# A change to a kernel

A Trainium2 kernel in raw Bass. Each change is traced through the code before it is run; then its result is given, and at the end why.

## The inputs

The reference program's inputs, by name, type and shape:

~~~text
x: float32 [1250, 1024]
src: int32 [20000]
dst: int32 [20000]
L0_gnn_W: float32 [4, 1024, 256]
L0_gnn_a_l: float32 [4, 256]
L0_gnn_a_r: float32 [4, 256]
L0_ffn_rail_maker: float32 [4, 64, 16, 16]
L0_ffn_rail_up_proj: float32 [4, 64, 64, 16]
L0_ffn_w_cproj: float32 [1024, 16384]
L1_gnn_W: float32 [1024, 1024]
L1_gnn_b: float32 [1024]
L1_ffn_w1s: float32 [1024, 256]
L1_ffn_w2s: float32 [1024, 256]
L1_ffn_w3s: float32 [256, 1024]
L1_ffn_W1: float32 [8, 1024, 256]
L1_ffn_W2: float32 [8, 1024, 256]
L1_ffn_W3: float32 [8, 256, 1024]
L1_ffn_Wg: float32 [1024, 8]
~~~

## The kernel

This version passes the check below. Parts that the changes do not touch are left out, as marked.

~~~python
from contextlib import ExitStack
import concourse.bass as bass
from concourse import mybir
F32 = mybir.dt.float32
F32R = mybir.dt.float32r
F16 = mybir.dt.float16
I32 = mybir.dt.int32
U16 = mybir.dt.uint16
ALU = mybir.AluOpType
ACT = mybir.ActivationFunctionType
AX = mybir.AxisListType
NODES = 1250
# ... lines 13 to 15 left out
P = 125
TILES = NODES // P
# ... lines 18 to 22 left out
BANK = 512
# ... lines 24 to 30 left out
SLOTS = (NODES - EXPERTS) // SLOT + EXPERTS
# ... lines 32 to 34 left out
class Core:
# ... lines 36 to 38 left out
    def sb(self, name, shape, dt):
        return self.ctx.enter_context(self.nc.sbuf_tensor(f"{self.stage}_{name}", shape, dt))
    def ps(self, name, shape):
        return self.ctx.enter_context(self.nc.psum_tensor(f"{self.stage}_{name}", shape, F32))
    def sem(self, name):
        semaphore = self.nc.alloc_semaphore(f"{self.stage}_{name}")
        self.spent.append(semaphore)
        return semaphore
def recycle(nc):
# ... lines 48 to 59 stand in the diff
            pool.wait_ge(ident_zero, 1)
# ... lines 61 to 67 stand in the diff
        src_f, dst_f = c.sb("src_f", [P, 2 * CHUNKS], F32), c.sb("dst_f", [P, 2 * CHUNKS], F32)
        iota_i = c.sb("iota_i", [P, NODES], I32)
        iota_h = c.sb("iota_h", [P, NODES], F16)
# ... lines 71 to 77 stand in the diff
        ends_all = c.sb("ends_all", [P, 2 * GROUPS], F32)
        tile_start_i, tile_start = c.sb("tile_start_i", [1, TILES, GROUPS], I32), c.sb("tile_start", [1, TILES, GROUPS], F32)
        group_up_i, group_up = c.sb("group_up_i", [1, TILES, GROUPS], I32), c.sb("group_up", [1, TILES, GROUPS], F32)
        group_down_i, group_down = c.sb("group_down_i", [1, TILES, GROUPS], I32), c.sb("group_down", [1, TILES, GROUPS], F32)
        before_i, before = c.sb("before_i", [1, TILES, TILES], I32), c.sb("before", [1, TILES, TILES], F32)
        reach_hi = c.sb("reach_hi", [1, TILES, GROUPS], F32)
        reach_lo = c.sb("reach_lo", [1, TILES, GROUPS], F32)
        meets = c.sb("meets", [1, TILES, GROUPS], F32)
        up_val, down_val = c.sb("up_val", [1, TILES, GROUPS], F32), c.sb("down_val", [1, TILES, GROUPS], F32)
        low, low1, high = c.sb("low", [1, TILES], F32), c.sb("low1", [1, TILES], F32), c.sb("high", [1, TILES], F32)
        last, width = c.sb("last", [1, TILES], F32), c.sb("width", [1, TILES], F32)
# ... lines 89 to 102 stand in the diff
        def load_bounds(eng, t):
            first = eng.value_load(bounds[0:1, 0, bass.ds(t, 1)], min_val=0, max_val=GROUPS - 1)
            groups = eng.value_load(bounds[0:1, 1, bass.ds(t, 1)], min_val=1, max_val=GROUPS)
            done = eng.value_load(bounds[0:1, 2, bass.ds(t, 1)], min_val=0, max_val=CHUNKS * TILES)
            return first, groups, done
        with nc.Block() as block:
            @block.sync
# ... lines 110 to 122 stand in the diff
                sp.wait_ge(u_stored, 16 * (TILES + 1))
                sp.wait_ge(tu_stored, 16 * (TILES + 1))
            @block.gpsimd
            def _(pool):
                nc.gpsimd.iota(iota_i[:], [[1, NODES]], base=0, channel_multiplier=0).then_inc(iotas, 1)
                nc.gpsimd.iota(tile_start_i[:], [[P, TILES], [0, GROUPS]], base=0, channel_multiplier=0).then_inc(iotas, 1)
                nc.gpsimd.iota(group_up_i[:], [[0, TILES], [1, GROUPS]], base=1, channel_multiplier=0).then_inc(iotas, 1)
                nc.gpsimd.iota(group_down_i[:], [[0, TILES], [-1, GROUPS]], base=GROUPS - 1, channel_multiplier=0).then_inc(iotas, 1)
                nc.gpsimd.iota(before_i[:], [[-1, TILES], [1, TILES]], base=0, channel_multiplier=0).then_inc(iotas, 1)
# ... lines 132 to 142 stand in the diff
                nc.vector.tensor_copy(src_f[:, 0:CHUNKS], src_i[:]).then_inc(floats, 1)
                nc.vector.tensor_copy(dst_f[:, 0:CHUNKS], dst_i[:]).then_inc(floats, 1)
                dve.wait_ge(floats, 2)
                by_group = dst_f[:, 0:CHUNKS].rearrange("p (g c) -> p g c", c=GROUP)
                nc.vector.tensor_reduce(ends[:, 0:GROUPS], by_group, AX.X, ALU.max).then_inc(ends_mine, 1)
                nc.vector.tensor_reduce(ends[:, GROUPS:2 * GROUPS], by_group, AX.X, ALU.min).then_inc(floats, 1)
                dve.wait_ge(floats, 3)
                nc.vector.tensor_scalar(ends[:, GROUPS:2 * GROUPS], ends[:, GROUPS:2 * GROUPS], -1.0, None,
                                        ALU.mult).then_inc(ends_mine, 1)
                dve.wait_ge(iotas, 6)
                nc.vector.tensor_copy(iota_h[:], iota_i[:])
# ... lines 154 to 189 left out
                with dve.Fori(0, TILES) as t:
                    first, groups, done = load_bounds(dve, t)
                    with dve.Fori(0, groups) as g:
                        for k in range(GROUP):
                            dve.wait_ge(hot_used, done + g * GROUP + (k + 1))
                            nc.vector.tensor_scalar(hot_src[k][:], iota_h[:], src_f[:, bass.ds((first + g) * GROUP + k, 1)], None,
                                                    ALU.is_equal)
                            nc.vector.tensor_scalar(hot_dst[k][:], iota_h[:, bass.ds(t * P, P)],
                                                    dst_f[:, bass.ds((first + g) * GROUP + k, 1)], None,
                                                    ALU.is_equal).then_inc(hot_ready, 1)
                    dve.wait_ge(x_in, 16)
                    row_stats(nc, stat_parts, X, t)
            @block.tensor
# ... lines 203 to 239 stand in the diff
    return st
def layer_stats(nc, stage, stat_parts, mean_var, rstd):
    with ExitStack() as ctx:
        c = Core(nc, ctx, stage)
# ... lines 244 to 246 left out
        with nc.Block() as block:
            @block.vector
            def _(dve):
                nc.vector.memset(eps[:], EPS)
                for t in range(TILES):
                    st = nc.vector.bn_aggr(mean_var[:, t, :], stat_parts[:, t, :, :])
                st.then_inc(stats_in, 1)
                dve.wait_ge(std_in, 1)
                nc.vector.reciprocal(rstd[:], std[:]).then_inc(done, 1)
                dve.wait_ge(done, 1)
            @block.scalar
            def _(act):
                act.wait_ge(stats_in, 1)
                nc.scalar.activation(std[:], mean_var[:, :, 1], ACT.Sqrt, bias=eps[:]).then_inc(std_in, 1)
def by_twos(eng, step):
    with eng.Fori(0, TILES // 2 - 1) as i:
# ... lines 263 to 266 left out
def by_twos_after_first(eng, first, step):
    first()
    with eng.Fori(1, TILES // 2 - 1) as i:
# ... lines 270 to 274 left out
def node_linear(nc, kind, X, mean_var, rstd, ident, w, out_hi, out_lo, extra):
    LANDS = 4
    PIECES = KT
    with ExitStack() as ctx:
        c = Core(nc, ctx, kind)
        w_land = [c.sb(f"w_land{k}", [128, 2, BANK], F32) for k in range(LANDS)]
        w_part = {n: c.sb(f"w_{n}", [128, KT, DIM], F32R) for n in ("hi", "lo")}
        xn = [c.sb(f"xn{k}", [P, DIM], F32) for k in range(2)]
        xt = [{n: c.sb(f"xt_{n}{k}", [128, KT, P], F32R) for n in ("hi", "lo")} for k in range(2)]
        z = [{n: c.sb(f"z_{n}{k}", [P, DIM], F32R) for n in ("hi", "lo")} for k in range(2)]
        rows = c.sb("rows", [P, 2, DIM], F32)
        mixed = c.sb("mixed", [P, 2, DIM], F32)
        ps_x = [c.ps(f"ps_x{h}", [128, 4, 128]) for h in range(2)]
        ps_z = [c.ps(f"ps_z{k}", [P, 2 * BANK]) for k in range(2)]
# ... lines 289 to 291 left out
        xn_set, turned, xt_hi_set, xt_lo_set = c.sem("xn_set"), c.sem("xt_turned"), c.sem("xt_hi_set"), c.sem("xt_lo_set")
# ... lines 293 to 298 left out
        def piece_of(tensor, q):
            half, k = q // 4, 2 * (q % 4)
            return tensor[:, k:k + 2, half * BANK:(half + 1) * BANK]
        def split_low(eng, q):
            eng.wait_ge(w_hi_set, q + 1)
            eng.tensor_tensor(piece_of(w_part["lo"], q), w_land[q % LANDS][:], piece_of(w_part["hi"], q).bitcast(F32),
                              ALU.subtract).then_inc(w_lo_set[q % 2], 1)
        with nc.Block() as block:
            @block.sync
            def _(sp):
# ... lines 309 to 313 left out
                for n, row in enumerate(row_list):
# ... lines 315 to 329 left out
            def _(pool):
                for q in range(0, PIECES, 2):
                    split_low(nc.gpsimd, q)
            @block.scalar
            def _(act):
                def split_high(q):
                    act.wait_ge(w_in[q % LANDS], 16 * (q // LANDS + 1))
                    nc.scalar.copy(piece_of(w_part["hi"], q), w_land[q % LANDS][:]).then_inc(w_hi_set, 1)
                def x_hi(t, b):
                    act.wait_ge(turned, t + 1)
                    act.wait_ge(z_sum, 2 * t + 2)
                    for h in range(2):
                        cp = nc.scalar.copy(xt[b]["hi"][:, 4 * h:4 * h + 4, :], ps_x[h][:, :, 0:P])
                    cp.then_inc(xt_hi_set, 1)
# ... lines 344 to 348 left out
                def step(i, b, last):
# ... lines 350 to 353 left out
                    for half in range(2):
                        cols = slice(half * BANK, (half + 1) * BANK)
                        if kind == "attention":
                            act.wait_ge(z_sum, 2 * t + half + 1 + 4)
                            nc.scalar.copy(z[b]["hi"][:, cols], ps_z[b][:, cols]).then_inc(z_hi_set, 1)
# ... lines 359 to 365 left out
            def _(dve):
# ... lines 367 to 373 left out
                        sub = nc.vector.tensor_tensor(xt[b]["lo"][:, 4 * h:4 * h + 4, :], ps_x[h][:, :, 0:P],
                                                      xt[b]["hi"][:, 4 * h:4 * h + 4, :].bitcast(F32), ALU.subtract)
# ... lines 376 to 383 left out
                def step(i, b, last):
# ... lines 385 to 387 left out
                    if not (isinstance(i, int) and i == TILES // 2 - 1):
                        dve.wait_ge(turned, t + 1)
                        normalise(t + 2, b)
                    dve.wait_ge(z_stored[b], 32 * i + 32)
                    for half in range(2):
                        cols = slice(half * BANK, (half + 1) * BANK)
# ... lines 394 to 402 left out
                            nc.vector.tensor_tensor(z[b]["lo"][:, cols], ps_z[b][:, cols],
                                                    z[b]["hi"][:, cols].bitcast(F32), ALU.subtract).then_inc(z_lo_set, 1)
# ... lines 405 to 410 left out
                            nc.vector.scalar_tensor_tensor(z[b]["lo"][:, cols], mixed[:, 0, cols], extra[1][:, bass.ds(t, 1)],
                                                           z[b]["hi"][:, cols].bitcast(F32), ALU.mult,
                                                           ALU.subtract).then_inc(z_lo_set, 1)
# ... lines 414 to 420 left out
            def _(pe):
                pe.sem_inc(z_sum, 4)
                def turn(t, b):
                    pe.wait_ge(xn_set, t + 1)
                    for k in range(KT):
                        mm = nc.tensor.transpose(ps_x[k // 4][:, k % 4, 0:P], xn[b][:, k * 128:(k + 1) * 128],
                                                 ident[0:P, 0:P])
                    mm.then_inc(turned, 1)
                turn(0, 0)
                def step(i, b, last):
                    t = 2 * i + b
                    at_start = isinstance(t, int) and t == 0
                    pe.wait_ge(xt_lo_set, t + 1)
                    if not last:
                        turn(t + 1, 1 - b)
                    for half in range(2):
                        pe.wait_ge(z_lo_set, 2 * t + half + 1)
                        cols = slice(half * BANK, (half + 1) * BANK)
                        for k in range(KT):
# ... lines 440 to 442 left out
                            for n, (l, r) in enumerate(SPLIT):
# ... lines 444 to 450 left out
def attention(nc, X, ident, counts, counts_t, z_hi, z_lo, el, er, dis, stat_parts):
# ... lines 452 to 457 left out
    with ExitStack() as ctx:
        c = Core(nc, ctx, "att")
        ct = c.sb("ct", [P, TILES, NODES], U16)
        row_a, row_b = c.sb("row_a", [P, HEADS, NODES], F32), c.sb("row_b", [P, HEADS, NODES], F32)
        zh = [{n: c.sb(f"zh_{n}{k}", [P, TILES, ZW], F32R) for n in ("hi", "lo")} for k in range(2)]
# ... lines 463 to 469 left out
        pool_tick, sync_tick, max_out = c.sem("pool_tick"), c.sem("sync_tick"), c.sem("max_out")
# ... lines 471 to 476 left out
        with ExitStack() as inner:
            ci = Core(nc, inner, "rows")
            cnt = [ci.sb(f"cnt{k}", [P, NODES], U16) for k in range(2)]
            no_edge = [ci.sb(f"no_edge{k}", [P, NODES], F32) for k in range(2)]
            junk = ci.sb("junk", [P, HEADS, NODES], mybir.dt.bfloat16)
            ps_row = [ci.ps(f"ps_row{k}", [128, 3, BANK]) for k in range(2)]
            with nc.Block() as block:
                @block.sync
                def _(sp):
                    for b in range(2):
                        sp.dma_start(cnt[b][:], counts[b * P:(b + 1) * P, :]).then_inc(cnt_in[b], 16)
                    sp.dma_start(ct[:], counts_t.rearrange("(t p) d -> p t d", p=P)).then_inc(ct_in, 16)
                    for b in range(2):
                        for n, d in (("hi", z_hi), ("lo", z_lo)):
                            sp.wait_ge(ones_set, 1)
                            sp.dma_start(zh[b][n][:, :, 0:HEAD_F].bitcast(F32),
                                         d.rearrange("(t p) (h f) -> p h t f", p=P, h=HEADS)[:, b]).then_inc(z_in[b], 16)
                    with sp.Fori(0, TILES // 2 - 1) as i:
                        for b in range(2):
                            sp.wait_ge(edgeless, 2 * i + b + 1)
                            sp.sem_inc(sync_tick, 1)
                            sp.dma_start(cnt[b][:], counts[bass.ds(i * (2 * P) + (b + 2) * P, P), :]).then_inc(cnt_in[b], 16)
                @block.gpsimd
                def _(pool):
                    for b in range(2):
                        for n, c0, value in (("hi", HEAD_F, 1.0), ("hi", HEAD_F + 1, 0.0), ("lo", HEAD_F, 0.0),
                                             ("lo", HEAD_F + 1, 0.0)):
                            ms = nc.gpsimd.memset(zh[b][n][:, :, c0:c0 + 1].bitcast(F32), value)
                    ms.then_inc(ones_set, 1)
                @block.vector
                def _(dve):
# ... lines 508 to 510 left out
                    with dve.Fori(0, TILES // 2) as i:
# ... lines 512 to 534 left out
                def _(act):
                    def take_rows(n, row, h):
                        act.wait_ge(rows_turned, n + 1)
                        for a, w in ((0, 4), (4, 4), (8, TILES - 8)):
                            cp = nc.scalar.copy(row[:, h, a * P:(a + w) * P], ps_row[n % 2][0:P, a // 4, 0:w * P])
                        cp.then_inc(rows_set, 1)
# ... lines 541 to 544 left out
                    with act.Fori(0, TILES // 2) as i:
# ... lines 546 to 556 left out
                def _(pe):
                    def spread(n, col, h):
                        if n >= 2:
                            pe.wait_ge(rows_set, n - 1)
                        for t in range(TILES):
                            mm = nc.tensor.transpose(ps_row[n % 2][:, t // 4, (t % 4) * P:(t % 4 + 1) * P],
                                                     col[:, t, h:h + 1].broadcast_to((P, 128)), ident[0:P, 0:P])
                        mm.then_inc(rows_turned, 1)
                    for h in range(HEADS):
                        spread(h, el, h)
                    pe.wait_ge(cols_set, 4)
                    for h in range(HEADS):
                        spread(HEADS + 2 * h, col_a, h)
                        spread(HEADS + 2 * h + 1, col_b, h)
        low, arg, wexp = [[c.sb(f"{n}{k}", [P, HALF], F32) for k in range(2)] for n in ("low", "arg", "wexp")]
        wt = [c.sb(f"wt{k}", [P, HALF], F32) for k in range(DEEP)]
        pt = [{n: c.sb(f"pt_{n}{k}", [P, HALF], F32R) for n in ("hi", "lo")} for k in range(DEEP)]
# ... lines 574 to 579 left out
        with nc.Block() as block:
            @block.sync
            def _(sp):
                with sp.Fori(0, 1) as i:
                    for b in range(2):
                        sp.wait_ge(taken, 2 * b + 3)
                        for n, d in (("hi", z_hi), ("lo", z_lo)):
                            sp.dma_start(zh[b][n][:, :, 0:HEAD_F].bitcast(F32),
                                         d.rearrange("(t p) (h f) -> p h t f", p=P, h=HEADS)[:, b + 2]).then_inc(z_in[b], 16)
                for b in range(2):
                    sp.wait_ge(z_in[b], 64)
            @block.gpsimd
            def _(pool):
                pool.sem_inc(pt_lo_set, DEEP)
                with pool.Fori(0, 2) as i:
                    for m in range(STEPS):
                        pool.wait_ge(pt_hi_set, i * STEPS + m + 1)
                        pool.sem_inc(pool_tick, 1)
                        nc.gpsimd.tensor_tensor(pt[m % DEEP]["lo"][:], wt[m % DEEP][:], pt[m % DEEP]["hi"][:].bitcast(F32),
                                                ALU.subtract).then_inc(pt_lo_set, 1)
# ... lines 600 to 651 left out
            def _(act):
                act.sem_inc(exp_set, 2)
                with act.Fori(0, 2) as i:
                    for m in range(STEPS + 2):
# ... lines 656 to 667 left out
                        if m >= 2:
# ... lines 669 to 671 left out
                            nc.scalar.copy(pt[k % DEEP]["hi"][:], wt[k % DEEP][:]).then_inc(pt_hi_set, 1)
            @block.tensor
            def _(pe):
                pe.sem_inc(used, DEEP)
                with pe.Fori(0, 2) as i:
                    for m, (b, half, s) in enumerate(body):
                        if half == 0 and s == 0:
                            pe.wait_ge(z_in[b], 32 * i + 32)
                        if s == 0:
                            pe.wait_ge(taken, i * 4 + m // TILES + 1)
                        pe.wait_ge(pt_lo_set, i * STEPS + m + 1 + DEEP)
                        for d in range(HALF_T):
                            for n, (l, r) in enumerate(SPLIT):
                                mm = nc.tensor.matmul(ps_o[:, d, 0:ZW], pt[m % DEEP][l][:, d * P:(d + 1) * P],
                                                      zh[b][r][:, s, :], start=(s == 0 and n == 0),
                                                      stop=(s == TILES - 1 and n == 2))
                        mm.then_inc(used, 1)
def rails(nc, X, mean_var, rstd, ident, maker, up, cproj, stat_parts):
# ... lines 690 to 692 left out
    with ExitStack() as ctx:
# ... lines 694 to 703 left out
        hid = [{n: c.sb(f"hid_{n}{k}", [128, HEADS, W], F32R) for n in ("hi", "lo")} for k in range(2)]
        w_land = [c.sb(f"w_land{k}", [128, DIM], F32) for k in range(2)]
        w = [{n: c.sb(f"w_{n}{k}", [128, K4, DIM], F32R) for n in ("hi", "lo")} for k in range(2)]
# ... lines 707 to 716 left out
        sync_tick, pool_tick = c.sem("sync_tick"), c.sem("pool_tick")
# ... lines 718 to 724 left out
        with nc.Block() as block:
# ... lines 726 to 751 left out
            def _(pool):
# ... lines 753 to 758 left out
                def hidden_hi(m, k):
                    pool.wait_ge(gelu_set, m + 2)
                    pool.wait_ge(acc_sum, 4 * m + 4)
                    pool.sem_inc(pool_tick, 1)
                    nc.gpsimd.tensor_copy(hid[k]["hi"][:], act_f[k][:]).then_inc(hid_hi_set, 1)
# ... lines 764 to 767 left out
                def body(s, b, last):
                    if not last:
                        pool.wait_ge(comb_in, 64 * s + 128)
                        pool.wait_ge(prep_sum, 4 * s + 4)
                        pool.sem_inc(pool_tick, 1)
# ... lines 773 to 778 left out
            def _(act):
                act.sem_inc(gelu_set, 1)
                def prep_round(s, g):
# ... lines 782 to 784 left out
                    nc.scalar.copy(tmp[g % 2][:, 0:n], ps_prep[g % 2][:, 0:n]).then_inc(prep_hi, 1)
                def w_round(s, k, b):
                    act.wait_ge(w_in[k % 2], 32 * s + (16 if k < 2 else 32))
                    nc.scalar.copy(w[b]["hi"][:, k, :], w_land[k % 2][:]).then_inc(w_hi_set, 1)
# ... lines 789 to 831 left out
                    nc.vector.tensor_tensor(w[b]["lo"][:, k, :], w_land[k % 2][:], w[b]["hi"][:, k, :].bitcast(F32),
                                            ALU.subtract).then_inc(w_lo_set, 1)
                def hidden_lo(m, k):
                    dve.wait_ge(hid_hi_set, m + 1)
                    nc.vector.tensor_tensor(hid[k]["lo"][:], act_f[k][:], hid[k]["hi"][:].bitcast(F32),
                                            ALU.subtract).then_inc(hid_lo_set, 1)
# ... lines 838 to 915 left out
def aggregate(nc, X, ident, counts, h_hi, h_lo, dis, stat_parts):
    with ExitStack() as ctx:
        c = Core(nc, ctx, "agg")
        cnt = c.sb("cnt", [P, TILES, NODES], U16)
        h = {n: c.sb(f"h_{n}", [P, TILES, DIM], F32R) for n in ("hi", "lo")}
        cf = [c.sb(f"cf{k}", [P, TILES, P], F32) for k in range(2)]
        cp = [{n: c.sb(f"c_{n}{k}", [P, TILES, P], F32R) for n in ("hi", "lo")} for k in range(2)]
# ... lines 923 to 926 left out
        with nc.Block() as block:
            @block.sync
            def _(sp):
                by_tile = counts.rearrange("(t p) s -> p t s", p=P)
                sp.dma_start(cnt[:, :, 0:2 * P], by_tile[:, :, 0:2 * P]).then_inc(cnt_in, 16)
                for t in range(TILES):
                    if t == TILES // 2:
                        sp.dma_start(cnt[:, :, 2 * P:NODES], by_tile[:, :, 2 * P:NODES]).then_inc(cnt_rest_in, 16)
                    for n, d in (("hi", h_hi), ("lo", h_lo)):
                        sp.dma_start(h[n][:, t, :].bitcast(F32), d[t * P:(t + 1) * P, :]).then_inc(h_in[t], 16)
            @block.vector
            def _(dve):
# ... lines 939 to 941 left out
                def matrix(j, b):
# ... lines 943 to 946 left out
                    nc.vector.tensor_tensor(cf[b][:, j, :], cf[b][:, j, :], ident[0:P, 0:P], ALU.add).then_inc(self_set, 1)
                    dve.wait_ge(hi_set, j + 1)
                    nc.vector.tensor_tensor(cp[b]["lo"][:], cf[b][:], cp[b]["hi"][:].bitcast(F32),
                                            ALU.subtract).then_inc(lo_set, 1)
# ... lines 951 to 968 left out
            def _(act):
                def step(i, b, last):
                    j = 2 * i + b
                    act.wait_ge(self_set, j + 1)
                    act.wait_ge(summed, 2 * j + 2)
                    nc.scalar.copy(cp[b]["hi"][:], cf[b][:]).then_inc(hi_set, 1)
                by_twos(act, step)
# ... lines 976 to 1013 left out
class Expert:
    def __init__(self, c, rows, weights):
        self.rows = rows
        self.x = [c.sb(f"x{k}", [rows, DIM], F32) for k in range(2)]
        self.xt = [{n: c.sb(f"xt_{n}{k}", [128, KT, rows], F32R) for n in ("hi", "lo")} for k in range(2)]
        self.w12 = [{n: c.sb(f"w12_{n}{k}", [128, KT, 2 * INTER], F32R) for n in ("hi", "lo")} for k in range(weights)]
        self.w3 = [{n: c.sb(f"w3_{n}{k}", [128, 2, DIM], F32R) for n in ("hi", "lo")} for k in range(weights)]
# ... lines 1021 to 1023 left out
        self.gt = {n: c.sb(f"gt_{n}", [128, 2, rows], F32R) for n in ("hi", "lo")}
# ... lines 1025 to 1029 left out
        self.turned = c.sem("turned")
# ... lines 1031 to 1044 left out
        self.pool_tick, self.sync_tick = c.sem("pool_tick"), c.sem("sync_tick")
# ... lines 1046 to 1051 left out
def shared_expert(nc, X, mean_var, rstd, ident, w1, w2, w3, wg, xn_out, logits):
    with ExitStack() as ctx:
# ... lines 1054 to 1056 left out
        wg_part = {n: c.sb(f"wg_{n}", [128, KT, EXPERTS], F32R) for n in ("hi", "lo")}
# ... lines 1058 to 1061 left out
        with nc.Block() as block:
            @block.sync
            def _(sp):
                sp.dma_start(wg_f[:], wg.rearrange("(k p) f -> p k f", p=128)).then_inc(wg_in, 16)
                for n, w in enumerate((w1, w2, w3)):
                    sp.dma_start(e.landed(n), w.rearrange("(k p) f -> p k f", p=128)).then_inc(e.land_in[n], 16)
                for b in range(2):
                    sp.sem_inc(x_stored[b], 16)
                def store(t, b):
                    sp.wait_ge(e.x_set, t + 1)
                    sp.sem_inc(e.sync_tick, 1)
                    sp.dma_start(xn_out[bass.ds(t * P, P), :], e.x[b][:]).then_inc(x_stored[b], 16)
                tiles_of(sp, TILES, lambda t, b, left: store(t, b))
                for b in range(2):
                    sp.wait_ge(x_stored[b], 16 * (TILES // 2 + 1))
            @block.scalar
            def _(act):
                act.wait_ge(wg_in, 16)
                nc.scalar.copy(wg_part["hi"][:], wg_f[:]).then_inc(wg_hi_set, 1)
                for n in range(3):
                    act.wait_ge(e.land_in[n], 16)
                    nc.scalar.copy(e.piece(0, "hi", n), e.landed(n)).then_inc(e.split_hi[n], 1)
                def x_hi(t, b):
                    act.wait_ge(e.turned, t + 1)
                    act.wait_ge(e.up_sum, t + 1)
                    for h in range(2):
                        cp = nc.scalar.copy(e.xt[b]["hi"][:, 4 * h:4 * h + 4, :], e.ps_x[h][:, :, 0:P])
                    cp.then_inc(e.xt_hi_set, 1)
# ... lines 1090 to 1096 left out
                def step(t, b, left):
                    act.wait_ge(e.g_turned, t + 1)
                    act.wait_ge(e.y_sum, t + 1)
                    nc.scalar.copy(e.gt["hi"][:], e.ps_g[:, :, 0:P]).then_inc(e.gt_hi_set, 1)
# ... lines 1101 to 1106 left out
            def _(dve):
                dve.sem_inc(e.gate_set, 2)
                dve.sem_inc(e.y_taken, 1)
                def normalise(t, b):
                    if not isinstance(t, int) or t >= 2:
                        dve.wait_ge(e.turned, t - 1)
# ... lines 1113 to 1118 left out
                        sub = nc.vector.tensor_tensor(e.xt[b]["lo"][:, 4 * h:4 * h + 4, :], e.ps_x[h][:, :, 0:P],
                                                      e.xt[b]["hi"][:, 4 * h:4 * h + 4, :].bitcast(F32), ALU.subtract)
# ... lines 1121 to 1133 left out
                nc.vector.tensor_tensor(wg_part["lo"][:], wg_f[:], wg_part["hi"][:].bitcast(F32),
                                        ALU.subtract).then_inc(wg_lo_set, 1)
# ... lines 1136 to 1139 left out
                    nc.vector.tensor_tensor(e.piece(0, "lo", n), e.landed(n), e.piece(0, "hi", n).bitcast(F32),
                                            ALU.subtract).then_inc(e.split_lo[n], 1)
# ... lines 1142 to 1145 left out
                    nc.vector.tensor_tensor(e.gt["lo"][:], e.ps_g[:, :, 0:P], e.gt["hi"][:].bitcast(F32),
                                            ALU.subtract).then_inc(e.gt_lo_set, 1)
# ... lines 1148 to 1157 left out
            def _(pe):
                pe.sem_inc(e.up_sum, 2)
                pe.sem_inc(e.y_sum, 1)
                def turn(t, b):
                    pe.wait_ge(e.x_set, t + 1)
                    if not isinstance(t, int) or t >= 1:
                        pe.wait_ge(e.xt_lo_set, t)
                    for k in range(KT):
                        mm = nc.tensor.transpose(e.ps_x[k // 4][:, k % 4, 0:P], e.x[b][:, k * 128:(k + 1) * 128],
                                                 ident[0:P, 0:P])
                    mm.then_inc(e.turned, 1)
# ... lines 1169 to 1215 left out
def route(nc, logits, ident, tokens_d, tokens, slot_expert):
    with ExitStack() as ctx:
# ... lines 1218 to 1236 left out
        ps_rank, ps_all = c.ps("ps_rank", TE), c.ps("ps_all", TE)
# ... lines 1238 to 1240 left out
        with nc.Block() as block:
            @block.gpsimd
            def _(pool):
                nc.gpsimd.iota(nobody[:], [[0, SLOTS]], base=2 * NODES, channel_multiplier=0).then_inc(made, 1)
                nc.gpsimd.iota(rank_i[:], [[0, TILES], [-1, EXPERTS]], base=EXPERTS, channel_multiplier=0).then_inc(made, 1)
                nc.gpsimd.iota(level_i[:], [[0, EXPERTS], [SLOT, TILES]], base=0, channel_multiplier=0).then_inc(made, 1)
                nc.gpsimd.iota(order_i[:], [[-1, EXPERTS], [1, EXPERTS]], base=0, channel_multiplier=0).then_inc(made, 1)
                nc.gpsimd.iota(slot_i[:], [[1, SLOTS], [0, EXPERTS]], base=0, channel_multiplier=0).then_inc(made, 1)
                nc.gpsimd.iota(node[:], [[P, TILES]], base=0, channel_multiplier=1).then_inc(made, 1)
                nc.gpsimd.memset(ones[:], 1.0).then_inc(made, 1)
                pool.wait_ge(made, 7)
                nc.gpsimd.affine_select(out=upper[:], in_=ones[:], compare_op=ALU.is_gt, fill=0.0, base=0,
                                        pattern=[[1, P]], channel_multiplier=-1).then_inc(upper_set, 1)
                pool.wait_ge(pos_set, 1)
                pool.wait_ge(filled, 16)
                for t in range(TILES):
                    nc.gpsimd.indirect_dma_start(out=tokens_d, out_offset=bass.IndirectOffsetOnAxis(ap=pos_i[:, t:t + 1], axis=0),
                                                 in_=node[:, t:t + 1], in_offset=None).then_inc(sent, 16)
            @block.sync
            def _(sp):
                sp.wait_ge(made, 1)
                sp.dma_start(tokens_d.rearrange("(p j) a -> p (j a)", p=SLOT), nobody[:]).then_inc(filled, 16)
                sp.wait_ge(sent, 16 * TILES)
                sp.dma_start(tokens[:], tokens_d.rearrange("(j p) a -> p (j a)", p=SLOT),
                             allow_slow_non_contiguous=True).then_inc(back, 16)
                sp.wait_ge(back, 16)
# ... lines 1267 to 1303 left out
            def _(pe):
                pe.wait_ge(hot_set, 1)
                pe.wait_ge(upper_set, 1)
                flat = hot[:].rearrange("p t e -> p (t e)")
                nc.tensor.matmul(ps_rank[:].rearrange("p t e -> p (t e)"), upper[:], flat, start=True, stop=True)
                nc.tensor.matmul(ps_all[:].rearrange("p t e -> p (t e)"), ones[:], flat, start=True,
                                 stop=True).then_inc(ranked, 1)
def routed_experts(nc, ident, W1, W2, W3, xn_d, y_d, tokens, slot_expert):
    with ExitStack() as ctx:
# ... lines 1313 to 1318 left out
        x_in = [c.sem(f"x_in{k}") for k in range(2)]
        y_set, y_stored = c.sem("y_set"), [c.sem(f"y_stored{k}") for k in range(2)]
        sources = [w.rearrange("e (k p) f -> e p k f", p=128) for w in (W1, W2, W3)]
        with nc.Block() as block:
            @block.sync
            def _(sp):
                def load(t, n):
                    if not isinstance(t, int) or t >= 1:
                        sp.wait_ge(e.split_lo[n], t)
                        sp.sem_inc(e.sync_tick, 1)
                    which = sp.value_load(slot_expert[0:1, bass.ds(t, 1)], min_val=0, max_val=EXPERTS - 1)
                    sp.dma_start(e.landed(n), sources[n][which]).then_inc(e.land_in[n], 16)
                for n in range(3):
                    load(0, n)
                with sp.Fori(1, SLOTS) as t:
                    for n in range(3):
                        load(t, n)
            @block.gpsimd
            def _(pool):
# ... lines 1338 to 1340 left out
                def gather(t, b):
                    if not isinstance(t, int) or t >= 2:
                        pool.wait_ge(e.turned, t - 1)
                        pool.wait_ge(x_in[b], 8 * t - 8 * b)
                    pool.sem_inc(e.pool_tick, 1)
                    nc.gpsimd.tensor_copy(who_in[b][:], tokens[:, bass.ds(t, 1)]).then_inc(who_set, 1)
                    pool.wait_ge(who_set, t + 1)
                    pool.sem_inc(e.pool_tick, 1)
                    nc.gpsimd.indirect_dma_start(out=e.x[b][:], out_offset=None, in_=xn_d,
                                                 in_offset=bass.IndirectOffsetOnAxis(ap=who_in[b][:], axis=0),
                                                 bounds_check=NODES - 1, oob_is_err=False).then_inc(x_in[b], 16)
                def scatter(t, b):
                    if not isinstance(t, int) or t >= 2:
                        pool.wait_ge(y_stored[b], 8 * t - 8 * b)
                    pool.sem_inc(e.pool_tick, 1)
# ... lines 1356 to 1358 left out
                    pool.sem_inc(e.pool_tick, 1)
                    nc.gpsimd.indirect_dma_start(out=y_d, out_offset=bass.IndirectOffsetOnAxis(ap=who_out[b][:], axis=0),
                                                 in_=y[b][:], in_offset=None, bounds_check=NODES - 1,
# ... lines 1362 to 1373 left out
            def _(act):
                def split(t, b, n):
                    act.wait_ge(e.land_in[n], 16 * t + 16)
                    if not isinstance(t, int) or t >= 2:
                        act.wait_ge(e.y_sum if n == 2 else e.up_sum, t if n == 2 else t + 1)
                    nc.scalar.copy(e.piece(b, "hi", n), e.landed(n)).then_inc(e.split_hi[n], 1)
                def x_hi(t, b):
                    act.wait_ge(e.turned, t + 1)
                    act.wait_ge(e.up_sum, t + 1)
                    for h in range(2):
                        cp = nc.scalar.copy(e.xt[b]["hi"][:, 4 * h:4 * h + 4, :], e.ps_x[h][:])
                    cp.then_inc(e.xt_hi_set, 1)
# ... lines 1386 to 1398 left out
                def step(t, b, left):
                    act.wait_ge(e.g_turned, t + 1)
                    act.wait_ge(e.y_sum, t + 1)
                    nc.scalar.copy(e.gt["hi"][:], e.ps_g[:]).then_inc(e.gt_hi_set, 1)
# ... lines 1403 to 1410 left out
                    if not isinstance(t, int) or t >= 2:
                        act.wait_ge(y_stored[b], 8 * t - 8 * b)
                    nc.scalar.copy(y[b][:], e.ps_y[:]).then_inc(y_set, 1)
# ... lines 1414 to 1417 left out
            def _(dve):
# ... lines 1419 to 1422 left out
                        sub = nc.vector.tensor_tensor(e.xt[b]["lo"][:, 4 * h:4 * h + 4, :], e.ps_x[h][:],
                                                      e.xt[b]["hi"][:, 4 * h:4 * h + 4, :].bitcast(F32), ALU.subtract)
# ... lines 1425 to 1428 left out
                        nc.vector.tensor_tensor(e.piece(b, "lo", n), e.landed(n), e.piece(b, "hi", n).bitcast(F32),
                                                ALU.subtract).then_inc(e.split_lo[n], 1)
                def gate(t, b):
                    dve.wait_ge(e.gelu_set, t + 1)
                    if not isinstance(t, int) or t >= 2:
# ... lines 1434 to 1445 left out
                    nc.vector.tensor_tensor(e.gt["lo"][:], e.ps_g[:], e.gt["hi"][:].bitcast(F32),
                                            ALU.subtract).then_inc(e.gt_lo_set, 1)
# ... lines 1448 to 1456 left out
            def _(pe):
                pe.sem_inc(e.up_sum, 2)
                pe.sem_inc(e.y_sum, 1)
                def turn(t, b):
                    pe.wait_ge(x_in[b], 8 * t - 8 * b + 16)
                    if not isinstance(t, int) or t >= 1:
                        pe.wait_ge(e.xt_lo_set, t)
                    for k in range(KT):
                        mm = nc.tensor.transpose(e.ps_x[k // 4][:, k % 4, :], e.x[b][:, k * 128:(k + 1) * 128], ident[:])
                    mm.then_inc(e.turned, 1)
                def up(t, b):
# ... lines 1468 to 1471 left out
                    for k in range(KT):
                        for n, (l, r) in enumerate(SPLIT):
# ... lines 1474 to 1476 left out
                def down(t, b):
                    pe.wait_ge(e.gt_lo_set, t + 1)
                    pe.wait_ge(e.split_lo[2], t + 1)
                    if not isinstance(t, int) or t >= 1:
                        pe.wait_ge(y_set, t)
                    for half in range(2):
                        cols = slice(half * BANK, (half + 1) * BANK)
                        for k in range(2):
                            for n, (l, r) in enumerate(SPLIT):
# ... lines 1486 to 1488 left out
                turn(0, 0)
                up(0, 0)
                turn(1, 1)
                def step(t, b, left):
                    pe.wait_ge(e.gate_set, t + 3)
                    if not isinstance(t, int) or t >= 1:
                        pe.wait_ge(e.gt_lo_set, t)
                    for k in range(2):
                        mm = nc.tensor.transpose(e.ps_g[:, k, :], e.gate[b][:, k * 128:(k + 1) * 128], ident[:])
# ... lines 1498 to 1500 left out
                    if left >= 2:
                        turn(t + 2, b)
# ... lines 1503 to 1512 left out
            def _(sp):
                for t in range(TILES):
                    sp.dma_start(y[:, t, :], y_d[t * P:(t + 1) * P, :]).then_inc(y_in[t], 16)
                for t in range(TILES):
                    sp.wait_ge(added, t + 1)
                    sp.dma_start(out[t * P:(t + 1) * P, :], y[:, t, :]).then_inc(stored, 16)
                sp.wait_ge(stored, 16 * TILES)
            @block.vector
            def _(dve):
                for t in range(TILES):
                    dve.wait_ge(y_in[t], 16)
                    nc.vector.tensor_tensor(y[:, t, :], y[:, t, :], X[:, t, :], ALU.add).then_inc(added, 1)
def program(nc, out, x, src, dst, W0, a_l, a_r, maker, up, cproj, W1g, b1g, w1s, w2s, w3s, W1, W2, W3, Wg):
# ... lines 1526 to 1528 left out
    counts, counts_t = scratch("counts", (NODES, NODES), U16), scratch("counts_t", (NODES, NODES), U16)
    z_hi, z_lo = scratch("z_hi_d", (NODES, DIM)), scratch("z_lo_d", (NODES, DIM))
    xn_d, y_d = scratch("xn_d", (NODES, DIM)), scratch("y_d", (NODES, DIM))
    tokens_d = scratch("tokens_d", (SLOTS * SLOT, 1), I32)
    with ExitStack() as ctx:
        keep = Core(nc, ctx, "keep")
        X = keep.sb("X", [P, TILES, DIM], F32)
        ident = keep.sb("ident", [128, 128], F32)
        mean_var, rstd = keep.sb("mean_var", [P, TILES, 2], F32), keep.sb("rstd", [P, TILES], F32)
        el, er = keep.sb("el", [P, TILES, HEADS], F32), keep.sb("er", [P, TILES, HEADS], F32)
# ... lines 1539 to 1547 stand in the diff
        layer_stats(nc, "stats1", stat_parts, mean_var, rstd)
        rails(nc, X, mean_var, rstd, ident, maker, up, cproj, stat_parts)
        layer_stats(nc, "stats2", stat_parts, mean_var, rstd)
        node_linear(nc, "graph", X, mean_var, rstd, ident, W1g, z_hi, z_lo, (b1g, dis))
        aggregate(nc, X, ident, counts, z_hi, z_lo, dis, stat_parts)
        recycle(nc)
        layer_stats(nc, "stats3", stat_parts, mean_var, rstd)
        shared_expert(nc, X, mean_var, rstd, ident, w1s, w2s, w3s, Wg, xn_d, logits)
        route(nc, logits, ident, tokens_d, tokens, slot_expert)
        routed_experts(nc, ident, W1, W2, W3, xn_d, y_d, tokens, slot_expert)
        finish(nc, X, y_d, out)
def kernel(x, src, dst, L0_gnn_W, L0_gnn_a_l, L0_gnn_a_r, L0_ffn_rail_maker, L0_ffn_rail_up_proj, L0_ffn_w_cproj,
# ... lines 1560 to 1563 left out
    laid = {
        "x": np.asarray(x),
        "src": np.asarray(src).reshape(CHUNKS, P).T,
        "dst": np.asarray(dst).reshape(CHUNKS, P).T,
# ... lines 1568 to 1583 left out
    out = nc.dram_tensor("out", (NODES, DIM), F32, kind="ExternalOutput").ap()
# ... lines 1585 to 1587 left out
~~~

## The check

Each version is built for the chip and then run in the instruction-level simulator with its race detector on. The run must end, and the outputs must be finite and agree with the reference within bounds. A version can fail by a data race, a semaphore race, a deadlock, NaN or inf, wrong values, a read of memory that it has not written, or a refusal by the build. The simulator fills memory that was never written with NaN and refuses most reads of bytes that still belong to an earlier tile.

## Change 1, to the kernel above

~~~diff
--- before.py
+++ after.py
@@ -48,12 +48,9 @@
     nc.clear_and_free_semaphores(list(Core.spent))
     Core.spent.clear()
     nc.all_engine_barrier()
-def constants(nc, keep, x, X, x_in, ident):
+def constants(nc, keep, ident):
     ident_zero, ident_set = keep.sem("ident_zero"), keep.sem("ident_set")
     with nc.Block() as block:
-        @block.sync
-        def _(sp):
-            sp.dma_start(X[:], x.rearrange("(t p) d -> p t d", p=P)).then_inc(x_in, 16)
         @block.gpsimd
         def _(pool):
             nc.gpsimd.memset(ident[:], 0.0).then_inc(ident_zero, 1)
@@ -61,7 +58,7 @@
             nc.gpsimd.affine_select(out=ident[:], in_=ident[:], compare_op=ALU.not_equal, fill=1.0, base=0,
                                     pattern=[[-1, 128]], channel_multiplier=1).then_inc(ident_set, 1)
             pool.wait_ge(ident_set, 1)
-def count_edges(nc, src, dst, ident, counts, counts_t, X, x_in, stat_parts):
+def count_edges(nc, src, dst, ident, counts, counts_t, x, X, stat_parts):
     with ExitStack() as ctx:
         c = Core(nc, ctx, "count")
         src_i, dst_i = c.sb("src_i", [P, CHUNKS], I32), c.sb("dst_i", [P, CHUNKS], I32)
@@ -71,7 +68,7 @@
         zeros_h = c.sb("zeros_h", [P, P], F16)
         hot_src = [c.sb(f"hot_src{k}", [P, NODES], F16) for k in range(GROUP)]
         hot_dst = [c.sb(f"hot_dst{k}", [P, P], F16) for k in range(GROUP)]
-        count_f = c.sb("count_f", [P, NODES], F32)
+        count_f = [c.sb(f"count_f{k}", [P, NODES], F32) for k in range(2)]
         count_u = c.sb("count_u", [P, NODES], U16)
         count_tu = c.sb("count_tu", [P, TILES, P], U16)
         ends = c.sb("ends", [P, 2 * GROUPS], F32)
@@ -89,14 +86,15 @@
         earlier = c.sb("earlier", [1, TILES, TILES], F32)
         offset = c.sb("offset", [1, TILES], F32)
         bounds = c.sb("bounds", [1, 3, TILES], I32)
-        ps_count = c.ps("ps_count", [P, 3 * BANK])
-        ps_t = c.ps("ps_t", [P, 3, BANK])
-        edges_in, iotas, floats = c.sem("edges_in"), c.sem("iotas"), c.sem("floats")
+        ps_count = [c.ps(f"ps_count{k}", [P, 3 * BANK]) for k in range(2)]
+        ps_t = c.ps("ps_t", [P, 2, BANK])
+        x_in, edges_in, iotas, floats = c.sem("x_in"), c.sem("edges_in"), c.sem("iotas"), c.sem("floats")
         ends_mine, ends_out = c.sem("ends_mine"), c.sem("ends_out")
         step, bounds_out = c.sem("bound_step"), c.sem("bounds_out")
         hot_ready, hot_used = c.sem("hot_ready"), c.sem("hot_used")
         counted, f_ready, u_ready = c.sem("counted"), c.sem("f_ready"), c.sem("u_ready")
         turned, tu_ready = c.sem("turned"), c.sem("tu_ready")
+        rounds = ((0, 4), (4, 8), (8, TILES))
         u_stored, tu_stored = c.sem("u_stored"), c.sem("tu_stored")
         sync_tick, pool_tick = c.sem("sync_tick"), c.sem("pool_tick")
         columns = [(0, BANK), (BANK, 2 * BANK), (2 * BANK, NODES)]
@@ -110,13 +108,14 @@
             def _(sp):
                 sp.dma_start(src_i[:], src).then_inc(edges_in, 16)
                 sp.dma_start(dst_i[:], dst).then_inc(edges_in, 16)
+                sp.dma_start(X[:], x.rearrange("(t p) d -> p t d", p=P)).then_inc(x_in, 16)
                 sp.sem_inc(u_stored, 16)
                 sp.sem_inc(tu_stored, 16)
                 with sp.Fori(0, TILES) as t:
                     sp.wait_ge(u_ready, t + 1)
                     sp.sem_inc(sync_tick, 1)
                     sp.dma_start(counts[bass.ds(t * P, P), :], count_u[:]).then_inc(u_stored, 16)
-                    sp.wait_ge(tu_ready, t + 1)
+                    sp.wait_ge(tu_ready, 3 * t + 3)
                     sp.sem_inc(sync_tick, 1)
                     sp.dma_start(counts_t.rearrange("(j p) d -> p j d", p=P)[:, :, bass.ds(t * P, P)],
                                  count_tu[:]).then_inc(tu_stored, 16)
@@ -132,11 +131,13 @@
                 nc.gpsimd.memset(zeros_h[:], 0.0).then_inc(iotas, 1)
                 pool.wait_ge(ends_mine, 2)
                 nc.gpsimd.partition_all_reduce(ends_all[:], ends[:], P, bass.bass_isa.ReduceOp.max).then_inc(ends_out, 1)
-                with pool.Fori(0, TILES) as t:
-                    pool.wait_ge(f_ready, t + 1)
-                    pool.wait_ge(u_stored, 16 * t + 16)
-                    pool.sem_inc(pool_tick, 1)
-                    nc.gpsimd.tensor_copy(count_u[:], count_f[:]).then_inc(u_ready, 1)
+                with pool.Fori(0, TILES // 2) as i:
+                    for b in range(2):
+                        t = 2 * i + b
+                        pool.wait_ge(f_ready, t + 1)
+                        pool.wait_ge(u_stored, 16 * t + 16)
+                        pool.sem_inc(pool_tick, 1)
+                        nc.gpsimd.tensor_copy(count_u[:], count_f[b][:]).then_inc(u_ready, 1)
             @block.vector
             def _(dve):
                 dve.wait_ge(edges_in, 32)
@@ -203,37 +204,61 @@
             def _(pe):
                 pe.sem_inc(hot_used, GROUP)
                 pe.wait_ge(bounds_out, 1)
-                with pe.Fori(0, TILES) as t:
+                def add_up(t, b):
                     first, groups, done = load_bounds(pe, t)
-                    for a, b in columns:
-                        nc.tensor.matmul(ps_count[:, a:b], zeros_h[:], iota_h[:, a:b], start=True, stop=False)
+                    if not isinstance(t, int) or t >= 2:
+                        pe.wait_ge(f_ready, t - 1)
+                    for lo, hi in columns:
+                        nc.tensor.matmul(ps_count[b][:, lo:hi], zeros_h[:], iota_h[:, lo:hi], start=True, stop=False)
                     with pe.Fori(0, groups) as g:
                         for k in range(GROUP):
                             pe.wait_ge(hot_ready, done + g * GROUP + (k + 1))
-                            for a, b in columns:
-                                mm = nc.tensor.matmul(ps_count[:, a:b], hot_dst[k][:], hot_src[k][:, a:b],
+                            for lo, hi in columns:
+                                mm = nc.tensor.matmul(ps_count[b][:, lo:hi], hot_dst[k][:], hot_src[k][:, lo:hi],
                                                       start=False, stop=False)
                             mm.then_inc(hot_used, 1)
-                    for a, b in columns:
-                        mm = nc.tensor.matmul(ps_count[:, a:b], zeros_h[:], iota_h[:, a:b], start=False, stop=True)
+                    for lo, hi in columns:
+                        mm = nc.tensor.matmul(ps_count[b][:, lo:hi], zeros_h[:], iota_h[:, lo:hi], start=False, stop=True)
                     mm.then_inc(counted, 1)
+                def turn(t, b):
                     pe.wait_ge(f_ready, t + 1)
-                    for j in range(TILES):
-                        mm = nc.tensor.transpose(ps_t[:, j // 4, (j % 4) * P:(j % 4 + 1) * P],
-                                                 count_f[:, j * P:(j + 1) * P], ident[0:P, 0:P])
-                    mm.then_inc(turned, 1)
+                    for r, (lo, hi) in enumerate(rounds):
+                        if not isinstance(t, int) or t > 0 or r == 2:
+                            pe.wait_ge(tu_ready, 3 * t + r - 1)
+                        for j in range(lo, hi):
+                            mm = nc.tensor.transpose(ps_t[:, (b + r) % 2, (j - lo) * P:(j - lo + 1) * P],
+                                                     count_f[b][:, j * P:(j + 1) * P], ident[0:P, 0:P])
+                        mm.then_inc(turned, 1)
+                add_up(0, 0)
+                add_up(1, 1)
+                turn(0, 0)
+                with pe.Fori(1, TILES // 2) as i:
+                    for b in range(2):
+                        add_up(2 * i + b, b)
+                        turn(2 * i + b - 1, 1 - b)
+                turn(TILES - 1, 1)
             @block.scalar
             def _(act):
-                with act.Fori(0, TILES) as t:
+                def take_sums(t, b):
                     act.wait_ge(counted, t + 1)
+                    if not isinstance(t, int) or t >= 2:
+                        act.wait_ge(turned, 3 * t - 3)
+                        act.wait_ge(u_ready, t - 1)
+                    nc.scalar.copy(count_f[b][:], ps_count[b][:, 0:NODES]).then_inc(f_ready, 1)
+                def take_turned(t, b):
                     act.wait_ge(tu_stored, 16 * t + 16)
-                    act.wait_ge(u_stored, 16 * t + 16)
-                    nc.scalar.copy(count_f[:], ps_count[:, 0:NODES]).then_inc(f_ready, 1)
-                    act.wait_ge(turned, t + 1)
-                    for a, b in ((0, 4), (4, 8), (8, TILES)):
-                        cp = nc.scalar.copy(count_tu[:, a:b, :].rearrange("p a b -> p (a b)"),
-                                            ps_t[:, a // 4, 0:(b - a) * P])
-                    cp.then_inc(tu_ready, 1)
+                    for r, (lo, hi) in enumerate(rounds):
+                        act.wait_ge(turned, 3 * t + r + 1)
+                        nc.scalar.copy(count_tu[:, lo:hi, :].rearrange("p a b -> p (a b)"),
+                                       ps_t[:, (b + r) % 2, 0:(hi - lo) * P]).then_inc(tu_ready, 1)
+                take_sums(0, 0)
+                take_sums(1, 1)
+                take_turned(0, 0)
+                with act.Fori(1, TILES // 2) as i:
+                    for b in range(2):
+                        take_sums(2 * i + b, b)
+                        take_turned(2 * i + b - 1, 1 - b)
+                take_turned(TILES - 1, 1)
 def row_stats(nc, stat_parts, X, t):
     for half in range(2):
         st = nc.vector.bn_stats(stat_parts[:, t, half, :], X[:, t, half * BANK:(half + 1) * BANK])
@@ -1539,9 +1564,9 @@
         dis = keep.sb("dis", [P, TILES], F32)
         logits = keep.sb("logits", [P, TILES, EXPERTS], F32)
         tokens, slot_expert = keep.sb("tokens", [SLOT, SLOTS], I32), keep.sb("slot_expert", [1, SLOTS], I32)
-        stat_parts, x_in = keep.sb("stat_parts", [P, TILES, 2, 6], F32), keep.sem("x_in")
-        constants(nc, keep, x, X, x_in, ident)
-        count_edges(nc, src, dst, ident, counts, counts_t, X, x_in, stat_parts)
+        stat_parts = keep.sb("stat_parts", [P, TILES, 2, 6], F32)
+        constants(nc, keep, ident)
+        count_edges(nc, src, dst, ident, counts, counts_t, x, X, stat_parts)
         layer_stats(nc, "stats0", stat_parts, mean_var, rstd)
         node_linear(nc, "attention", X, mean_var, rstd, ident, W0, z_hi, z_lo, (a_l, a_r, el, er))
         attention(nc, X, ident, counts, counts_t, z_hi, z_lo, el, er, dis, stat_parts)
~~~

### Trace

1. Hunks in order.
- `constants` loses `x`, `X`, `x_in` and its sync block with the load of `X`.
- `count_edges` takes `x`, `X` instead of `X`, `x_in`.
- `count_f` becomes two `[P, NODES]` F32 buffers.
- `ps_count` becomes two `[P, 3 * BANK]` tensors; `ps_t` shrinks to `[P, 2, BANK]`; `x_in` is allocated here; `rounds` is new.
- Sync: the `X` load follows the edge loads; the `tu_ready` wait becomes `3 * t + 3`.
- Pool: loop by pairs, reading `count_f[b]`.
- TensorE: `add_up`, `turn`; `turned` rises three times per tile; `ps_t` bank `(b + r) % 2`.
- ScalarE: `take_sums`, `take_turned`; `tu_ready` rises three times per tile; the `u_stored` wait goes, a `u_ready` wait comes.
- `program`: calls adjusted.

2. Sizes. TILES = 1250 // 125 = 10. One BANK of F32 is 2048 bytes. PSUM: 3 + 3 + 2 = 8 banks = 16384 bytes per partition, exactly the 8 banks the Trainium skill's "PSUM — Partial Sum Buffer" states. No other PSUM tensor is printed in `count_edges` or `keep`. The fit is exact. SBUF grows by 5000 bytes per partition. A round writes at most 4 × 125 = 500 columns, inside one bank. Operands are of the former kinds: F32 SBUF into a transpose, PSUM read by ScalarE, SBUF only on Pool.

3. The moved load. The removed block carried no wait, only the `x_in` increment. The reader `row_stats` is behind `dve.wait_ge(x_in, 16)`, and only this DMA raises `x_in`, so 16 means landed. It does not share `edges_in`. `ident` is finished at `pool.wait_ge(ident_set, 1)` in the earlier block, before any transpose.

4. Order on the two engines. With S = sums and T = turn, TensorE runs S0, S1, T0, then i = 1: S2, T1, S3, T2; ... i = 4: S8, T7, S9, T8; then T9. For i = 1, b = 0 the turn is tile 1 with buffer 1; for b = 1 tile 2 with buffer 0. The buffer index is always t % 2. ScalarE runs the same sequence, and Pool uses t = 2i + b. Every tile 0 to 9 is summed and turned once.

5. `ps_count[b]`. Does S(t) overwrite a sum ScalarE is still reading? `pe.wait_ge(f_ready, t - 1)`: t = 2 needs 1, the copy of tile 0; t = 5 needs 4, tile 3; t = 9 needs 8, tile 7. Each is the previous user of that buffer. The read is behind `act.wait_ge(counted, t + 1)`, attached to the last matmul; the Trainium skill's "TensorE: Matmul & The Clock Gate" states that matmuls complete in program order. Each bank's group opens with `start=True` over the columns later accumulated, 0 to 1250, which are the columns copied. The two buffers lie in different banks.

6. `count_f[b]`. Writer `take_sums(t)`; earlier readers are T(t − 2) on TensorE and Pool's copy of t − 2. After T(k), `turned` is 3k + 3, so T(t − 2) gives 3t − 3: t = 2 needs 3, t = 9 needs 24 = T7 complete. `act.wait_ge(u_ready, t - 1)` at t = 2 needs 1, Pool's copy of tile 0. That replaces the dropped `u_stored` wait; `count_u` itself stays guarded by `pool.wait_ge(u_stored, 16 * t + 16)`. Readers wait `f_ready >= t + 1` in both `turn` and Pool. Both directions hold.

7. `ps_t` banks. Number the rounds n = 3t + r. The bank is (t + r) % 2 = n % 2, since 3t and t share parity: tile 0 uses 0, 1, 0; tile 1 uses 1, 0, 1; tile 2 uses 0, 1, 0. Is a bank rewritten under ScalarE's read? `pe.wait_ge(tu_ready, 3 * t + r - 1)` demands n − 1 copies, rounds 0 to n − 2, and n − 2 is the previous user of the bank. For t = 0: r = 0, 1 skip, r = 2 needs 1. For t = 1: 2, 3, 4. For t = 9: 26, 27, 28. Round n − 1, possibly still being read, is in the other bank. The copy waits `turned >= n + 1` and reads `0:(hi - lo) * P`: 500, 500, 250 columns, exactly those written in that round.

8. `count_tu`. The store of tile t waits `tu_ready >= 3t + 3`: 3, 6, ... 30, all three rounds. The next writes wait `tu_stored >= 16t + 16`: for t = 1, 32 = preset 16 plus the store of tile 0. The three copies in one tile write disjoint slices. The closing waits need 176 = 16 + 10 × 16 on both store semaphores, which the loop supplies.

9. Semaphore ambiguity. The Trainium skill's "DMA: Bandwidth & Descriptors" warns that two DMAs in flight on one semaphore can fill each other's count. The `counts` store of t is issued after `u_ready >= t + 1`, which follows Pool's wait for 16t + 16, so the previous store has landed. The `counts_t` store of t follows `tu_ready`, behind ScalarE's wait for 16t + 16. One DMA per semaphore is in flight. The presets by `sp.sem_inc` come before any such DMA is issued. `turned`, `counted`, `tu_ready`, `f_ready`, `u_ready` each have one incrementing engine.

10. Is there a cycle? After `pe.wait_ge(bounds_out, 1)`, S0, S1 need `hot_ready` only; VectorE needs `hot_used`, raised inside S, and `x_in`. take_sums 0 and 1 follow. T0 needs `f_ready` 1, and round 2 needs `tu_ready` 1 from take_turned(0), which needs `tu_stored` 16 (preset) and `turned` 1. S2 needs `f_ready` 1. take_sums(2) needs `counted` 3, `turned` 3, `u_ready` 1; Pool's tile 0 needs `f_ready` 1 and the preset. T1 needs `tu_ready` 2, 3 from tile 0, then 4 from take_turned(1), which follows take_sums(2) and needs `tu_stored` 32: sync passes `u_ready` 1 and `tu_ready` 3. take_sums(3) needs `u_ready` 2; Pool's tile 1 needs `u_stored` 32, already issued. In general Pool's tile t − 2 needs the `counts` store of t − 3, which sync reaches after `tu_ready >= 3(t − 4) + 3`, produced earlier on ScalarE than take_sums(t). At the end take_turned(9) needs `tu_stored` 160, the store of tile 8, which needs `u_ready` 9 and `tu_ready` 27, both reachable. No wait points forward.

11. One-hot buffers. `done` counts over tiles in ascending order, and `add_up` still runs 0 to 9 in order, so the `hot_ready` and `hot_used` values are unchanged. `bounds` is read after `pe.wait_ge(bounds_out, 1)`.

12. Build. `load_bounds` now appears at four places on TensorE, two inside `Fori(1, 5)`, each with three `value_load` calls and an inner `Fori`. The Trainium skill does not say how many registers that takes. Integer t in `bass.ds(t, 1)` has a like form in `load(0, n)` of `routed_experts`; `3 * t - 3` is a plain affine expression. The lines that compute `bounds` are left out.

13. Weighing. No printed line gives a race, a cycle or an unwritten read. The riskiest new access is the transpose into the shared `ps_t` bank, closed by `pe.wait_ge(tu_ready, 3 * t + r - 1)`. The remaining risk is a build refusal over registers or the full PSUM. The forecast is a pass.

Verdict before the run: it passes the check (chance of passing: 80 in 100).

### Result

The version passed the check.

## Why change 1 passed

A near version failed with a data race:

~~~text
PsumBankConflict: PSUM bank conflict (core 0): PE WRITE(count_ps_t) and the earlier Activation READ(count_ps_t) both use PSUM bank 6, partitions 0-31, and nothing orders them: the earlier instruction is Activation instruction #5 and engine PE is only synchronized with Activation instructions through #4.
Prior Instruction I-738 : ACT TensorCopy wait:S[count_turned]>=3 out=[dt.uint16@count_count_tu_set+1000:[[1250, 125], [1, 250]]] in=[dt.float32@count_ps_t_set:[[1024, 125], [1, 250]]]  update:S[count_tu_ready]++1
[cut]
~~~

From that version to this one:

~~~diff
--- before.py
+++ after.py
@@ -227,5 +227,5 @@
                             pe.wait_ge(tu_ready, 3 * t + r - 1)
                         for j in range(lo, hi):
-                            mm = nc.tensor.transpose(ps_t[:, r % 2, (j - lo) * P:(j - lo + 1) * P],
+                            mm = nc.tensor.transpose(ps_t[:, (b + r) % 2, (j - lo) * P:(j - lo + 1) * P],
                                                      count_f[b][:, j * P:(j + 1) * P], ident[0:P, 0:P])
                         mm.then_inc(turned, 1)
@@ -246,18 +246,18 @@
                         act.wait_ge(u_ready, t - 1)
                     nc.scalar.copy(count_f[b][:], ps_count[b][:, 0:NODES]).then_inc(f_ready, 1)
-                def take_turned(t):
+                def take_turned(t, b):
                     act.wait_ge(tu_stored, 16 * t + 16)
                     for r, (lo, hi) in enumerate(rounds):
                         act.wait_ge(turned, 3 * t + r + 1)
                         nc.scalar.copy(count_tu[:, lo:hi, :].rearrange("p a b -> p (a b)"),
-                                       ps_t[:, r % 2, 0:(hi - lo) * P]).then_inc(tu_ready, 1)
+                                       ps_t[:, (b + r) % 2, 0:(hi - lo) * P]).then_inc(tu_ready, 1)
                 take_sums(0, 0)
                 take_sums(1, 1)
-                take_turned(0)
+                take_turned(0, 0)
                 with act.Fori(1, TILES // 2) as i:
                     for b in range(2):
                         take_sums(2 * i + b, b)
-                        take_turned(2 * i + b - 1)
-                take_turned(TILES - 1)
+                        take_turned(2 * i + b - 1, 1 - b)
+                take_turned(TILES - 1, 1)
 def row_stats(nc, stat_parts, X, t):
     for half in range(2):
~~~

The tightest place is `ps_t`, cut to two banks while each tile still needs three rounds of transposes. Number the rounds n = 3t + r. `pe.wait_ge(tu_ready, 3 * t + r - 1)` demands n − 1 finished copies, so round n − 1 may still be under ScalarE's read. The wait suffices only if that round lies in the other bank. The index `(b + r) % 2`, with b = t % 2, equals n % 2 and secures this across tile borders.

The near version used `r % 2`: every tile ran banks 0, 1, 0. Round 0 of tile 1 waits for `tu_ready` 2, while the copy of tile 0's round 2 is the third increment and reads the same bank. The message names that copy: I-738 waits `count_turned>=3` and writes 250 columns at `count_tu` offset 1000 = 8 × 125. It reads `ps_t` with no offset, so bank 6 is the first bank of `ps_t`. The message's counts fit the code: two `take_sums` copies and three round copies make it Activation instruction #5, and #4 is the copy that raises `tu_ready` to 2, the value tile 1's round 0 waits for. The writer's own line is cut from the message.

The counts come from the code. The rule comes from the Trainium skill's "PSUM — Partial Sum Buffer": two engines on one bank and quadrant at once raise a collision error, and colliding reads return wrong data. The message agrees. A chip run: not run.

The trace in hindsight. Step 7 decided it: it showed the bank equals n % 2 and that the wait covers round n − 2, the bank's previous user. Dropping that parity gave the near version's conflict. Step 11 rested on the left-out lines that compute `bounds` for the meaning of `done`, and step 2's fit on no unprinted PSUM tensor. The result settles the doubts of steps 12 and 13: the build accepted the four `load_bounds` sites on TensorE, integer t in `bass.ds(t, 1)`, and all 8 banks in use.

To carry over. When a PSUM tensor is cut to two banks and an odd number of rounds runs per tile, number the rounds across tiles and check that the bank alternates at the tile border. The producer's wait must cover the last reader of that same bank.
